# A change to a kernel

A Trainium2 kernel in Tile. Each change is traced through the code before it is run; then its result is given, and at the end why.

## The inputs

From the reference program:

~~~python
kernel_name = 'mk_conv_attn_hybrid_d2_conv_nchw128_5bd47a'
~~~

The reference program's inputs, by name, type and shape:

~~~text
x: float32 [16, 128, 64, 64]
L0_conv_W_in: float32 [128, 512]
L0_conv_conv_w: float32 [256, 4]
L0_conv_conv_b: float32 [256]
L0_conv_W_xproj: float32 [256, 40]
L0_conv_W_dt: float32 [8, 256]
L0_conv_b_dt: float32 [256]
L0_conv_A_log: float32 [256, 16]
L0_conv_D_param: float32 [256]
L0_conv_W_out: float32 [256, 128]
L1_attn_W_kv: float32 [2048, 128]
L1_attn_q_proj: float32 [8, 128]
L1_ffn_gate_w: float32 [64, 128]
L1_ffn_gate_b: float32 [64]
L1_ffn_weight1: float32 [64, 129, 512]
L1_ffn_weight2: float32 [64, 513, 128]
~~~

## The kernel

This version passes the check below. Parts that the changes do not touch are left out, as marked.

~~~python
from contextlib import ExitStack
import concourse.bass as bass
import concourse.tile as tile
from concourse import mybir
from concourse.masks import make_identity
from concourse._compat import with_exitstack
F32 = mybir.dt.float32
BF16 = mybir.dt.bfloat16
AF = mybir.ActivationFunctionType
ALU = mybir.AluOpType
PSUM = bass.MemoryType.PSUM
DRAM = bass.MemoryType.DRAM
P = 128
L = 512
NEG = -3.0e38
OFF = -1.0e30
EXP_LN = "natural_log_exp_and_others"
class InOrder:
    def __init__(self, tc, engine):
        self.tc, self.engine = tc, engine
    def __getattr__(self, name):
        f = getattr(self.engine, name)
        return lambda *args, **kw: self.tc.keep_in_program_order(f(*args, **kw))
def bc(ap, shape):
    return ap.to_broadcast(list(shape))
@with_exitstack
def conv_attn_hybrid(ctx: ExitStack, tc: tile.TileContext, x, w_in, conv_w, conv_b, w_xproj, w_dt, b_dt,
                     a_log, d_param, w_out, w_kv, q_proj, gate_w, gate_b, weight1, weight2, out):
    nc = tc.nc
    NB, C, HH, WW = x.shape
    T = HH * WW
    NBLK = T // L
    NCH = T // P
    DI = w_in.shape[1] // 2
    NH2 = DI // P
    R, N = w_dt.shape[0], a_log.shape[1]
    NX = R + 2 * N
    KC = conv_w.shape[1]
    HD = q_proj.shape[0]
    E = gate_w.shape[0]
    HID = weight1.shape[2]
    NHB = HID // P
    O = weight2.shape[2]
    GC = C // 32
# ... lines 45 to 47 left out
    dram = ctx.enter_context(tc.tile_pool(name="dram", bufs=1, space=DRAM))
    t1_d = dram.tile([NB, C, T], F32, name="t1_d")
    t2_d = dram.tile([NB, C, T], F32, name="t2_d")
    g_d = dram.tile([NB // 2, P, T], F32, name="g_d")
    o_d = dram.tile([NB, E, O], F32, name="o_d")
    const = ctx.enter_context(tc.tile_pool(name="const", bufs=1))
    ident = const.tile([P, P], F32, name="ident")
    make_identity(nc, ident)
    ones = const.tile([P, P], F32, name="ones")
    nc.gpsimd.memset(ones, 1.0)
    mean_w = const.tile([P, P], F32, name="mean_w")
    nc.gpsimd.memset(mean_w, 1.0 / C)
    eps = const.tile([P, 1], F32, name="eps")
    nc.gpsimd.memset(eps, 1e-5)
    with ExitStack() as st:
        wp = st.enter_context(tc.tile_pool(name="wp", bufs=1))
        ps = st.enter_context(tc.tile_pool(name="ps", bufs=3, space=PSUM))
        acc = st.enter_context(tc.tile_pool(name="acc", bufs=1, space=PSUM))
        yps = st.enter_context(tc.tile_pool(name="yps", bufs=1, space=PSUM))
        bps = st.enter_context(tc.tile_pool(name="bps", bufs=1, space=PSUM))
        PE, DVE, ACT, POOL, SP = (InOrder(tc, e) for e in (nc.tensor, nc.vector, nc.scalar, nc.gpsimd, nc.sync))
        cmat = wp.tile([P, P], F32, name="cmat")
        nc.vector.tensor_tensor(cmat, ident, mean_w, ALU.subtract)
        identb = wp.tile([P, P], BF16, name="identb")
        nc.vector.tensor_copy(identb, ident)
        maskb = wp.tile([P, P], BF16, name="maskb")
        gmat = wp.tile([P, P], F32, name="gmat")
# ... lines 75 to 80 left out
        wc = wp.tile([P, KC, DI], F32, name="wc")
        wz = wp.tile([P, DI], F32, name="wz")
        wx = wp.tile([P, NH2, NX], F32, name="wx")
        wdt = wp.tile([R, DI], F32, name="wdt")
        wo = wp.tile([P, NH2, C], F32, name="wo")
        a_neg = wp.tile([P, NH2, N], F32, name="a_neg")
        cb = wp.tile([P, NH2], F32, name="cb")
        bdt = wp.tile([P, NH2], F32, name="bdt")
        dpar = wp.tile([P, NH2], F32, name="dpar")
        wk = wp.tile([P, HD, P], F32, name="wk")
        wv = wp.tile([P, HD, P], F32, name="wv")
        q1 = wp.tile([P, 4, 2, 32], F32, name="q1")
        e1 = wp.tile([P, L // P * 4, 2, 32], F32, name="e1")
        lh = [wp.tile([P, L], F32, name=f"lh{u}") for u in range(2)]
        rh = wp.tile([P, 4, L], F32, name="rh")
        carry = wp.tile([P, L // P, P], F32, name="carry")
        negc = wp.tile([P, 1], F32, name="negc")
        nc.vector.memset(negc, NEG)
        nc.vector.memset(q1, 0.0)
        nc.vector.memset(e1, 0.0)
        nc.vector.memset(carry, 0.0)
        for u in range(2):
            nc.vector.memset(lh[u], 0.0)
            nc.vector.memset(lh[u][64 * u : 64 * u + 32, :], -1.0)
            nc.vector.tensor_scalar(lh[u][64 * u : 64 * u + 32, :], lh[u][64 * u : 64 * u + 32, :],
                                    ident[64 * u : 64 * u + 32, 64 * u + 4 : 64 * u + 5], None, ALU.mult)
        nc.vector.memset(rh, 0.0)
        for x in range(4):
            nc.vector.tensor_copy(rh[:, x, :], bc(ident[:, x : x + 1], [P, L]))
        for x in range(4):
            nc.vector.tensor_copy(rh[64:, x, :], bc(ident[64:, 64 + x : 65 + x], [64, L]))
# ... lines 112 to 122 left out
        with tc.tile_pool(name="prep", bufs=1) as prep:
            mask = prep.tile([P, P], F32, name="mask")
# ... lines 125 to 128 left out
            wxs = prep.tile([P, DI], F32, name="wxs")
            nc.sync.dma_start(wxs, w_in[:, :DI])
            cw = prep.tile([P, DI, KC], F32, name="cw")
# ... lines 132 to 134 left out
            qn = prep.tile([HD, P], F32, name="qn")
            nc.sync.dma_start(qn, q_proj)
            qt_ps = ps.tile([P, L], F32, tag="ps", name="qt_ps")
            nc.tensor.transpose(qt_ps[:, :HD], qn, ident[:HD, :HD])
            for g in range(2):
                nc.vector.tensor_copy(q1[:, :, g, g], qt_ps[:, 4 * g : 4 * g + 4])
            kvn = prep.tile([P, HD, 2, C], F32, name="kvn")
            nc.sync.dma_start(kvn, w_kv.rearrange("(h d two) c -> d h two c", h=HD, two=2))
            for j, dst in ((0, wk), (1, wv)):
                for g in range(HD // 4):
                    tp = ps.tile([P, 4, P], F32, tag="ps", name="kvt_ps")
# ... lines 146 to 148 left out
        xp = st.enter_context(tc.tile_pool(name="xp", bufs=1))
        xsp = st.enter_context(tc.tile_pool(name="xsp", bufs=2))
        xbp = st.enter_context(tc.tile_pool(name="xbp", bufs=2))
        mp = st.enter_context(tc.tile_pool(name="mp", bufs=2))
        m1 = st.enter_context(tc.tile_pool(name="m1", bufs=1))
        dap = st.enter_context(tc.tile_pool(name="dap", bufs=13))
        hp_ = st.enter_context(tc.tile_pool(name="hp", bufs=2))
        bcp = st.enter_context(tc.tile_pool(name="bcp", bufs=5))
        tmp = st.enter_context(tc.tile_pool(name="tmp", bufs=6))
        vp_ = st.enter_context(tc.tile_pool(name="vp", bufs=2))
        a1 = st.enter_context(tc.tile_pool(name="a1", bufs=1))
        stp = st.enter_context(tc.tile_pool(name="stp", bufs=2))
        bcd = st.enter_context(tc.tile_pool(name="bcd", bufs=3, space=DRAM))
        NK = NB * NBLK
        blocks, gn, res, att = {}, {}, {}, {}
        def load_exp():
            tc.keep_in_program_order(nc.scalar.preload_act_table_set(EXP_LN))
        def softplus(out_, in_, bias):
            ACT.activation(out_, in_, AF.Softplus, bias=bias)
        def bank(name):
            return ps.tile([P, L], F32, tag="ps", name=name)
        def short(name):
            return tmp.tile([P, L], F32, tag="tmp", name=name)
        def gn_load(b, i):
            if i == 0:
                gn[b] = dict(stats=stp.tile([P, NBLK, 6], F32, tag="stats", name="stats"))
            t = short("xs")
            SP.dma_start(t, x_f[b, :, bass.ts(i, L)])
            gn[b]["t"] = t
        def gn_stats(b, i):
            DVE.bn_stats(gn[b]["stats"][:, i, :], gn[b]["t"])
        def gn_end(b):
            mv = stp.tile([P, 2], F32, tag="mv", name="mv")
# ... lines 182 to 184 left out
            gs = stp.tile([P, 4], F32, tag="gs", name="gs")
# ... lines 186 to 195 left out
        def load_block(k):
            b, i = divmod(k, NBLK)
            t = xbp.tile([P, KC - 1 + L], F32, tag="xb", name="xb")
            if i == 0:
                POOL.memset(t[:, : KC - 1], 0.0)
                SP.dma_start(t[:, KC - 1 :], x_f[b, :, :L])
            else:
                SP.dma_start(t, x_f[b, :, i * L - (KC - 1) : (i + 1) * L])
            blocks[k] = dict(k=k, b=b, i=i, xb=t)
        def norm_block(k):
            w = blocks[k]
            t, gs = w["xb"], gn[w["b"]]["gs"]
            t = t[:, KC - 1 :] if w["i"] == 0 else t
            ACT.activation(t, t, AF.Identity, bias=gs[:, 1:2], scale=gs[:, 3:4])
        def conv(k, a):
            w = blocks[k]
            pt = w[f"xs{a}"] = bank("xs_ps")
            for t in range(KC):
                PE.matmul(pt, wc[:, t, bass.ts(a, P)], w["xb"][:, t : t + L], start=(t == 0), stop=(t == KC - 1))
        def conv_silu(k):
            w = blocks[k]
            xc = w["xc"] = mp.tile([P, NH2, L], F32, tag="xc", name="xc")
            for a in range(NH2):
                ACT.activation(xc[:, a, :], w[f"xs{a}"], AF.Silu, bias=cb[:, a : a + 1])
        def gate_silu(k):
            w = blocks[k]
            z = w["z"] = m1.tile([P, NH2, L], F32, tag="z", name="z")
            for a in range(NH2):
                pt = bank("z_ps")
                PE.matmul(pt, wz[:, bass.ts(a, P)], w["xb"][:, KC - 1 :], start=True, stop=True)
                ACT.activation(z[:, a, :], pt, AF.Silu)
        def xproj(k):
            w = blocks[k]
            pt = bank("dbl_ps")
            for a in range(NH2):
                PE.matmul(pt[:NX, :], wx[:, a, :], w["xc"][:, a, :], start=(a == 0), stop=(a == NH2 - 1))
            dbl = w["dbl"] = m1.tile([NX, L], F32, tag="dbl", name="dbl")
            ACT.copy(dbl, pt[:NX, :])
        def store_bc(k):
            w = blocks[k]
            w["bcs"] = bcd.tile([2 * N, L], F32, tag="bcs", name="bcs")
            SP.dma_start(w["bcs"], w["dbl"][R:, :])
        def delta(k):
            w = blocks[k]
            d = w["delta"] = mp.tile([P, NH2, L], F32, tag="delta", name="delta")
            for a in range(NH2):
                pt = bank("dt_ps")
                PE.matmul(pt, wdt[:, bass.ts(a, P)], w["dbl"][:R, :], start=True, stop=True)
                softplus(d[:, a, :], pt, bdt[:, a : a + 1])
        def delta_x(k):
            w = blocks[k]
            du = w["du"] = m1.tile([P, NH2, L], F32, tag="du", name="du")
            DVE.tensor_tensor(du, w["delta"], w["xc"], ALU.mult)
        def skip(k):
            xc = blocks[k]["xc"]
            for a in range(NH2):
                ACT.activation(xc[:, a, :], xc[:, a, :], AF.Copy, scale=dpar[:, a : a + 1])
        def load_bc(k, n):
            w = blocks[k]
            t = w["bc", n] = bcp.tile([P, 2, L], F32, tag="bc", name="bct")
            SP.dma_start(t, w["bcs"][n : n + N + 1 : N, :].partition_broadcast(P))
        def decay(k, n):
            w = blocks[k]
            da = w["da", n] = dap.tile([P, NH2, L], F32, tag="da", name="da")
            for a in range(NH2):
                ACT.activation(da[:, a, :], w["delta"][:, a, :], AF.Exp, scale=a_neg[:, a, n : n + 1])
        def product(k, n):
            w = blocks[k]
            bx = w["bx"] = bps.tile([P, NH2, L], F32, tag="bx", name="bx")
            DVE.tensor_tensor(bx, w["du"], bc(w["bc", n][:, 0:1, :], [P, NH2, L]), ALU.mult)
        def scan(k, n, between):
            w = blocks[k]
            b, i = w["b"], w["i"]
            if n == 0 and i == 0:
                gn[b]["state"] = stp.tile([P, N, NH2], F32, tag="state", name="state")
            bt, da, bx = w.pop(("bc", n)), w["da", n], w.pop("bx")
            h = w["h", n] = hp_.tile([P, NH2, L], F32, tag="h", name="h")
# ... lines 273 to 278 left out
        def keep_state(k, n):
            w = blocks[k]
            h = w.pop(("h", n))
            if w["i"] < NBLK - 1:
                POOL.tensor_copy(gn[w["b"]]["state"][:, n, :], h[:, :, L - 1])
        def add_y(k, n):
            w = blocks[k]
            if n < 0:
                w["y"] = yps.tile([P, L // P, DI], F32, tag="y", name="y_ps")
                src = w["xc"]
            else:
                src = w.pop(("da", n))
            for c in range(L // P):
                for a in range(NH2):
                    PE.matmul(w["y"][:, c, bass.ts(a, P)], src[:, a, bass.ts(c, P)], ident,
                              start=(n < 0 and c % 2 == 0 and a == 0), stop=(n == N - 1),
                              is_transpose=True, skip_group_check=True)
        def take_y(k):
            w = blocks[k]
            yt = w["yt"] = a1.tile([P, L // P, DI], F32, tag="wm", name="yt", bufs=2)
            for c in range(0, L // P, 2):
                ACT.copy(yt[:, c : c + 2, :], w["y"][:, c : c + 2, :])
        def turn_y(k):
            w = blocks[k]
            for a in range(NH2):
                yb = w[f"yb{a}"] = bank("yb_ps")
                for c in range(L // P):
                    PE.transpose(yb[:, bass.ts(c, P)], w["yt"][:, c, bass.ts(a, P)], ident)
        def gate(k):
            w = blocks[k]
            for a in range(NH2):
                DVE.tensor_tensor(w["z"][:, a, :], w[f"yb{a}"], w["z"][:, a, :], ALU.mult)
        def tokens_of(w):
            J = L // HH
            return res[w["b"]].rearrange("p (i j) -> p j i", j=WW)[:, w["i"] * J : (w["i"] + 1) * J, :]
        def out_proj(k):
            w = blocks[k]
            w["o"] = bank("o_ps")
            for a in range(NH2):
                PE.matmul(w["o"], wo[:, a, :], w["z"][:, a, :], start=(a == 0), stop=(a == NH2 - 1 and w["i"] == 0))
            if w["i"]:
                PE.matmul(w["o"].rearrange("p (j i) -> p j i", j=L // HH), ident, tokens_of(w), start=False, stop=True)
        def load_residual(b, part):
            if part == 0:
                res[b] = xp.tile([P, T], F32, tag="xt", name="xt")
            SP.dma_start(res[b][:, bass.ts(part, T // 4)], x_f[b, :, bass.ts(part, T // 4)])
        def store_residual(b, part):
            SP.dma_start(t1_d[b, :, bass.ts(part, T // 4)], res[b][:, bass.ts(part, T // 4)])
        def set_aside(k):
            w = blocks[k]
            o = short("o")
            ACT.copy(o, w["o"])
            w["o"] = o
        def add_aside(k):
            w = blocks.pop(k)
            xv = tokens_of(w)
            DVE.tensor_tensor(xv, xv, w["o"].rearrange("p (j i) -> p j i", j=L // HH), ALU.add)
        def put_back(k):
            w = blocks.pop(k)
            ACT.copy(tokens_of(w), w["o"].rearrange("p (j i) -> p j i", j=L // HH))
        def load_x(m):
            b, i = divmod(m, NBLK)
            s = att.setdefault(m, {})
            s["x"] = xsp.tile([P, L], F32, tag="xs1", name="xs1")
            SP.dma_start(s["x"], t1_d[b, :, bass.ts(i, L)])
        def ln_center(m):
            s = att[m]
            s["cen"] = bank("cen_ps")
            PE.matmul(s["cen"], cmat, s.pop("x"), start=True, stop=True)
        def ln_square(m):
            s = att[m]
            s["sq"] = short("sq")
            ACT.activation(s["sq"], s["cen"], AF.Square)
        def ln_var(m):
            s = att[m]
            s["var"] = bank("var_ps")
            PE.matmul(s["var"], mean_w, s.pop("sq"), start=True, stop=True)
        def ln_scale(m):
            s = att[m]
            s["rstd"] = short("rstd")
            ACT.activation(s["rstd"], s.pop("var"), AF.Ln, bias=eps)
            ACT.activation(s["rstd"], s["rstd"], AF.Exp, scale=-0.5)
        def ln_apply(m):
            s = att[m]
            s["xn"] = a1.tile([P, L], F32, tag="xn", name="xn", bufs=2)
            DVE.tensor_tensor(s["xn"], s.pop("cen"), s.pop("rstd"), ALU.mult)
        def key(m, h):
            s = att[m]
            kp = bank("k_ps")
            PE.matmul(kp, wk[:, h, :], s["xn"], start=True, stop=True)
            s["kt", h] = short("kt")
            ACT.activation(s["kt", h], kp, AF.Silu)
        def score(m, g):
            s = att[m]
            if g == 0:
                s["s"] = acc.tile([P, L], F32, tag="acc", name="s_ps")
            for j in range(4):
                PE.matmul(s["s"][32 * j : 32 * j + 32, :], q1[:, j, g, :], s.pop(("kt", 4 * g + j)),
                          start=(g == 0), stop=(g == 1))
        def score_max(m):
            b, i = divmod(m, NBLK)
            s = att[m]
            if i == 0:
                gn[b]["mx"] = stp.tile([P, 1], F32, tag="mx0", name="mx0")
                gn[b]["den"] = stp.tile([P, 1], F32, tag="den0", name="den0")
            s["e"] = a1.tile([P, L], F32, tag="e", name="e", bufs=2)
            mx = s["mx"] = a1.tile([P, L], F32, tag="mx", name="mx")
            DVE.tensor_tensor_scan(mx, bc(negc, [P, L]), s["s"], NEG if i == 0 else gn[b]["mx"], ALU.max, ALU.max)
            DVE.tensor_copy(gn[b]["mx"], mx[:, L - 1 : L])
            DVE.tensor_tensor(s["e"], s["s"], mx, ALU.subtract)
        def spread_weights(m):
            s = att[m]
            for u in range(2):
                for q in range(2):
                    r = 64 * u + 32 * q
                    SP.dma_start(lh[u][64 * u + 2 * q : 64 * u + 2 * q + 2, :], s["e"][r : r + 2, :])
        def score_exp(m):
            s = att[m]
            s["w"] = short("w")
            ACT.activation(s["w"], s["e"], AF.Exp)
        def score_sum(m):
            b, i = divmod(m, NBLK)
            s = att[m]
            DVE.tensor_tensor_scan(s["mx"], bc(ones[:, 0:1], [P, L]), s["w"], 0.0 if i == 0 else gn[b]["den"],
                                   ALU.mult, ALU.add)
            DVE.tensor_copy(gn[b]["den"], s["mx"][:, L - 1 : L])
        def turn_weights(m):
            s = att[m]
            et = bank("et_ps")
            w = s.pop("w")
            for c in range(L // P):
                PE.transpose(et[:, bass.ts(c, P)], w[:, bass.ts(c, P)], ident)
            etv = et.rearrange("p (n q) -> p n q", q=32)[:, :, 0:2]
            ACT.copy(e1.rearrange("p n g q -> p n (g q)")[:, :, 0::33], etv)
        def score_log(m):
            s = att[m]
            ACT.activation(s["mx"], s["mx"], AF.Ln)
            ACT.activation(s["e"], s["mx"], AF.Exp, scale=-1.0)
        def spread_log(m):
            s = att[m]
            mx = s.pop("mx")
            for u in range(2):
                for q in range(2):
                    r = 64 * u + 32 * q
                    SP.dma_start(rh[64 * u + 4 : 64 * u + 5, 2 * q : 2 * q + 2, :], mx[r : r + 2, :])
        def value(m, c, g):
            s = att[m]
            if g == 0:
                s["v", c] = vp_.tile([P, HD, P], F32, tag="v", name="v")
            hs = bass.ts(g, 4)
            vp = ps.tile([P, 4, P], F32, tag="ps", name="v_ps")
            PE.matmul(vp.rearrange("p h d -> p (h d)"), s["xn"][:, bass.ts(c, P)],
                      wv[:, hs, :].rearrange("p h d -> p (h d)"), start=True, stop=True)
            ACT.activation(s["v", c][:, hs, :], vp, AF.Silu)
        def weights(m, c):
            s = att[m]
            wm = s["wm", c] = a1.tile([P, 2, 2, 2, P], F32, tag="wm", name="wm", bufs=2)
            for u in range(2):
                rp = bank("w_ps")
                PE.matmul(rp, identb, bc(maskb.unsqueeze(1), [P, 4, P]), start=True, stop=False)
                PE.matmul(rp, lh[u][:, bass.ts(c, P)], rh[:, :, bass.ts(c, P)],
                          start=False, stop=True)
                ACT.activation(wm[:, u].rearrange("p q g t -> p (q g t)"), rp, AF.Exp)
        def attend(m, c):
            s = att[m]
            if c % 2 == 0:
                s["o"] = acc.tile([P, L], F32, tag="acc", name="ao_ps")
            cols, v, wm = bass.ts(c % 2, P), s.pop(("v", c)), s.pop(("wm", c))
            for h in range(HD):
                g, j = divmod(h, 4)
                PE.matmul(s["o"][:, cols], v[:, h, :], wm[:, j // 2, j % 2, g, :], start=(c % 2 == 0 and h == 0),
                          stop=(h == HD - 1), skip_group_check=True)
            cp = s["cp", c] = bank("carry_ps")
            for g in range(2):
                for j in range(4):
                    PE.matmul(cp[32 * j : 32 * j + 32, :P], e1[:, 4 * c + j, g, :], v[:, 4 * g + j, :],
                              start=(g == 0), stop=(g == 1))
        def carry_on(m, c):
            s = att[m]
            cp = s.pop(("cp", c))
            if m % NBLK == 0 and c == 0:
                DVE.tensor_copy(carry[:, 0, :], cp[:, :P])
            else:
                DVE.tensor_tensor(carry[:, c, :], carry[:, (c - 1) % 4, :], cp[:, :P], ALU.add)
        def attend_before(m, c):
            s = att[m]
            if m % NBLK or c:
                PE.matmul(s["o"][:, bass.ts(c % 2, P)], carry[:, (c - 1) % 4, :], s["e"][:, bass.ts(c, P)], start=False,
                          stop=True, skip_group_check=True)
        def finish(m, half):
            b, i = divmod(m, NBLK)
            s = att[m] if half == 0 else att.pop(m)
            xs = s["x"][:, bass.ts(half, L // 2)]
            DVE.scalar_tensor_tensor(xs, s["o"][:, : L // 2], 1.0 / HD, xs, ALU.mult, ALU.add)
            SP.dma_start(t2_d[b, :, i * L + half * (L // 2) : i * L + (half + 1) * (L // 2)], xs)
        LAG = NBLK + 1
        LEAD, LEAD_BC = 8, 3
        order = [(k, n) for k in range(NK) for n in range(N)]
        made = 0
        def decays(k, n, count, lead=LEAD):
            nonlocal made
            for _ in range(count):
                if made < len(order) and made <= k * N + n + lead and order[made][0] in blocks \
                        and "delta" in blocks[order[made][0]]:
                    decay(*order[made])
                    made += 1
# ... lines 485 to 505 left out
        for k in range(NK + LAG + 1):
# ... lines 507 to 515 left out
            def between(n):
                if n == 6 and m is not None:
                    score_sum(m)
                if n == 15 and nxt is not None:
                    delta_x(nxt)
            def beside(n):
                if n == 0:
                    if mp_ is not None:
                        attend_before(mp_, 1)
                    if prev is not None:
# ... lines 526 to 580 left out
                if n == 7:
                    if mp_ is not None:
                        attend_before(mp_, 3)
                    if nxt is not None:
                        conv(nxt, 1)
                    decays(k, n, 2)
                    if m is not None:
                        score_log(m)
                    if nxt is not None:
                        conv_silu(nxt)
                    if mp_ is not None:
                        carry_on(mp_, 3)
                if n == 8:
# ... lines 594 to 598 left out
                    if nxt is not None:
                        xproj(nxt)
                    if m is not None:
                        value(m, 0, 1)
                if n == 9:
                    if cur is not None:
# ... lines 605 to 607 left out
                if n == 10:
                    if mn is not None:
                        ln_center(mn)
                        ln_square(mn)
                    if nxt is not None:
                        delta(nxt)
                    if mn is not None:
                        ln_var(mn)
                    load_exp()
                if n == 11:
                    if mn is not None:
                        ln_scale(mn)
                if n == 12:
                    if mn is not None:
                        ln_apply(mn)
                    if m is not None:
                        weights(m, 0)
                if n == 13:
                    if i == 1 and prev is not None:
                        add_aside(prev)
                    if m is not None:
                        weights(m, 1)
                        attend(m, 0)
                        attend_before(m, 0)
                if n == 14:
                    if m is not None:
                        attend(m, 1)
                        carry_on(m, 0)
                if n == 15:
                    if stat is not None:
                        gn_stats(*stat)
                    if m is not None:
                        carry_on(m, 1)
            for n in range(N):
# ... lines 642 to 656 left out
                if n == 4 and m is not None:
                    spread_weights(m)
# ... lines 659 to 662 left out
                if n == 8 and m is not None:
                    spread_log(m)
                if n == 8 and nxt is not None:
                    store_bc(nxt)
                if n == 8 and mn is not None:
# ... lines 668 to 676 left out
    ff = ctx.enter_context(tc.tile_pool(name="ff", bufs=1))
    pooled = ff.tile([P, E, 32], F32, name="pooled")
    nc.gpsimd.memset(pooled, 0.0)
    with ExitStack() as st:
        PE, DVE, ACT, POOL, SP = (InOrder(tc, e) for e in (nc.tensor, nc.vector, nc.scalar, nc.gpsimd, nc.sync))
        CB = L // P
        NG = CB * 2
        LATE = 12
        AHEAD = 5
        xps = st.enter_context(tc.tile_pool(name="rxps", bufs=2, space=PSUM))
        lps = st.enter_context(tc.tile_pool(name="rlps", bufs=1, space=PSUM))
        sps = st.enter_context(tc.tile_pool(name="rsps", bufs=1, space=PSUM))
        acc = st.enter_context(tc.tile_pool(name="racc", bufs=1, space=PSUM))
        big = st.enter_context(tc.tile_pool(name="big", bufs=2))
        tsp = st.enter_context(tc.tile_pool(name="tsp", bufs=12))
        xnp = st.enter_context(tc.tile_pool(name="xnp", bufs=LATE + 3))
        rp_ = st.enter_context(tc.tile_pool(name="rp", bufs=2))
        def bank():
            return sps.tile([P, CB, P], F32, tag="s", name="s_ps")
        cmat = rp_.tile([P, P], F32, name="cmat2", bufs=1)
        DVE.tensor_tensor(cmat, ident, mean_w, ALU.subtract)
        gn = rp_.tile([E, C], F32, name="gn", bufs=1)
        SP.dma_start(gn, gate_w)
        gb = rp_.tile([P, 1], F32, name="gb", bufs=1)
# ... lines 701 to 704 left out
        gt = rp_.tile([P, E], F32, name="gt", bufs=1)
# ... lines 706 to 708 left out
        gtc = rp_.tile([P, E], F32, name="gtc", bufs=1)
        DVE.tensor_copy(gtc, gc_ps[:, 0, :E])
        tc.keep_in_program_order(nc.scalar.preload_act_table_set(EXP_LN))
        NIT = NB // 2 * NBLK
        blk, pair = {}, {}
        def load_tokens(it):
            p, i = divmod(it, NBLK)
            w = blk[it] = {}
            w["t"] = [tsp.tile([P, L], F32, tag="t", name="t") for _ in range(2)]
            for j in range(2):
                SP.dma_start(w["t"][j], t2_d[2 * p + j, :, bass.ts(i, L)])
        def turn(it):
            w = blk[it]
            w["x"] = xps.tile([P, CB, 2, P], F32, tag="x", name="x_ps")
            for c in range(CB):
                for j in range(2):
                    PE.transpose(w["x"][:, c, j, :], w["t"][j][:, bass.ts(c, P)], ident)
        def logits(it):
            w = blk[it]
            w["l"] = lps.tile([P, NG, E], F32, tag="l", name="l_ps")
            for c in range(CB):
                for j in range(2):
                    PE.matmul(w["l"][:, 2 * c + j, :], w["t"][j][:, bass.ts(c, P)], gtc, start=True, stop=True)
            w.pop("t")
        def stats(it):
            w = blk[it]
            s6 = rp_.tile([P, NG, 6], F32, tag="s6", name="s6")
            mv = w["mv"] = rp_.tile([P, NG, 2], F32, tag="mv2", name="mv2")
            for g in range(NG):
                DVE.bn_stats(s6[:, g, :], w["x"][:, g // 2, g % 2, :])
            for g in range(NG):
                DVE.bn_aggr(mv[:, g, :], s6[:, g, :])
        def scales(it):
            w = blk[it]
            mv = w["mv"]
            rs = w["rs"] = rp_.tile([P, NG], F32, tag="rs", name="rs", bufs=3)
            ACT.activation(rs, mv[:, :, 1], AF.Ln, bias=eps)
            ACT.activation(rs, rs, AF.Exp, scale=-0.5)
        def shifts(it):
            w = blk[it]
            nm = w["nm"] = rp_.tile([P, NG], F32, tag="nm", name="nm", bufs=3)
            DVE.scalar_tensor_tensor(nm, w.pop("mv")[:, :, 0], -1.0, w["rs"], ALU.mult, ALU.mult)
        def scale_logits(it):
            w = blk[it]
            w["ls"] = rp_.tile([P, NG, E], F32, tag="ls", name="ls")
            DVE.tensor_tensor(w["ls"], w.pop("l"), bc(w["rs"].unsqueeze(2), [P, NG, E]), ALU.mult)
        def turn_logits(it):
            p, i = divmod(it, NBLK)
            w = blk[it]
            if i == 0:
                pair[p] = dict(lg=big.tile([P, T], F32, tag="lg", name="lg"),
                               top4=rp_.tile([P, NBLK // 2, 8], F32, tag="top4", name="top4"))
            ls = w.pop("ls").rearrange("p g e -> p (g e)")
            lp = bank()
            for c in range(CB):
                PE.transpose(lp[:, c, :], ls[:, bass.ts(c, P)], ident)
            ACT.activation(pair[p]["lg"][:, bass.ts(i, L)], lp.rearrange("p c t -> p (c t)"), AF.Identity, bias=gb)
        def normed(it):
            w = blk[it]
            x, rs, nm = w.pop("x"), w.pop("rs"), w.pop("nm")
            xn = w["xn"] = xnp.tile([P, CB, 2, P], F32, tag="xn", name="xn2")
            for g in range(NG):
                ACT.activation(xn[:, g // 2, g % 2, :], x[:, g // 2, g % 2, :], AF.Identity, bias=nm[:, g : g + 1],
                               scale=rs[:, g : g + 1])
        def largest_of(it):
            p, i = divmod(it, NBLK)
            if i % 2:
                DVE.max(pair[p]["top4"][:, i // 2, :], pair[p]["lg"][:, bass.ts(i // 2, 2 * L)])
        def choose(p, part):
            w = pair[p]
            if part == 0:
                top = rp_.tile([P, 8], F32, tag="top", name="top")
                DVE.max(top, w["top4"].rearrange("p a b -> p (a b)"))
                neg = rp_.tile([P, 1], F32, tag="neg", name="neg")
                DVE.tensor_scalar(neg, top[:, 0:1], -1.0, None, ALU.mult)
                w["g"] = big.tile([P, T], F32, tag="g", name="g")
                w["den"] = rp_.tile([P, 1], F32, tag="sden", name="sden")
                ACT.activation(w["g"], w["lg"], AF.Exp, bias=neg, accum_out=w["den"])
                w["rep"] = big.tile([P, T], F32, tag="rep", name="rep", bufs=1)
# ... lines 788 to 796 left out
        def turn_chosen(it):
            p, i = divmod(it, NBLK)
            w = blk[it]
            gp = bank()
            for c in range(CB):
                PE.transpose(gp[:, c, :], pair[p]["g"][:, i * L + c * P : i * L + (c + 1) * P], ident)
            w["gt"] = rp_.tile([P, CB, P], F32, tag="gT", name="gT")
            ACT.copy(w["gt"], gp)
        def pool_chosen(it):
            p, i = divmod(it, NBLK)
            w = blk.pop(it)
            if i == 0:
                pair[p]["pl"] = acc.tile([P, L], F32, tag="pl", name="pl")
# ... lines 810 to 814 left out
            if i == NBLK - 1:
                ps = pair[p]["ps"] = rp_.tile([P, P], F32, tag="pls", name="pls")
                ACT.copy(ps, pl[:, :P])
        def turn_pooled(p):
            tp = acc.tile([P, L], F32, tag="plt", name="plt")
            PE.transpose(tp[:, :P], pair.pop(p)["ps"], ident)
            DVE.tensor_copy(pooled[:, :, 2 * p : 2 * p + 2], tp[:, :P].rearrange("p (j e) -> p e j", j=2))
# ... lines 822 to 850 left out
    with ExitStack() as st:
        ps = st.enter_context(tc.tile_pool(name="eps", bufs=2, space=PSUM))
        wpool = st.enter_context(tc.tile_pool(name="ew", bufs=4))
        ep = st.enter_context(tc.tile_pool(name="ep", bufs=1))
        hp = st.enter_context(tc.tile_pool(name="hp", bufs=2))
        EG = 4
        b1n = ep.tile([E, HID], F32, name="b1n")
        nc.sync.dma_start(b1n, weight1[:, C, :])
        b2n = ep.tile([E, O], F32, name="b2n")
        nc.sync.dma_start(b2n, weight2[:, HID, :])
        sel = ep.tile([E, E, 32], F32, name="sel")
        nc.vector.tensor_copy(sel, bc(ident[:E, :E].unsqueeze(2), [E, E, 32]))
        for e0 in range(0, E, EG):
            w1 = wpool.tile([P, EG, HID], F32, tag="w1", name="w1")
            nc.sync.dma_start(w1, weight1[e0 : e0 + EG, :C, :].rearrange("e c h -> c e h"))
            w2 = wpool.tile([P, EG, NHB, O], F32, tag="w2", name="w2")
            for e in range(EG):
                nc.sync.dma_start(w2[:, e], weight2[e0 + e, :HID, :].rearrange("(k p) o -> p k o", p=P))
            hps = ps.tile([P, HID], F32, tag="hps", name="hps")
# ... lines 870 to 874 left out
            hs = hp.tile([P, HID], F32, tag="hs", name="hs")
            nc.scalar.activation(hs, hps, AF.Gelu)
            tps = ps.tile([P, NHB, P], F32, tag="tps", name="tps")
            for k in range(NHB):
                nc.tensor.transpose(tps[:, k, :], hs[:, bass.ts(k, P)], ident)
            ht = hp.tile([P, NHB, P], F32, tag="ht", name="ht")
            nc.vector.tensor_copy(ht, tps)
            ops = ps.tile([P, O], F32, tag="ops", name="ops")
# ... lines 883 to 888 left out
            os_ = hp.tile([P, O], F32, tag="os", name="os")
# ... lines 890 to 892 left out
    with ExitStack() as st:
        ps = st.enter_context(tc.tile_pool(name="cps", bufs=4, space=PSUM))
        cp = st.enter_context(tc.tile_pool(name="cp", bufs=2))
        for pr in range(NB // 2):
            on = cp.tile([P, O], F32, tag="on", name="on")
            nc.sync.dma_start(on, o_d[2 * pr : 2 * pr + 2].rearrange("b e o -> (b e) o"))
            g = cp.tile([P, T], F32, tag="g", name="gc")
            nc.sync.dma_start(g, g_d[pr])
            for j in range(2):
                b = 2 * pr + j
                t = cp.tile([P, T], F32, tag=f"t{j}", name=f"tc{j}")
                nc.sync.dma_start(t, t2_d[b])
                rows = slice(j * E, (j + 1) * E)
                for i in range(NBLK):
                    sl = bass.ts(i, L)
                    fp = ps.tile([P, L], F32, tag="ps", name="f_ps")
# ... lines 909 to 911 left out
_INS = ["x", "L0_conv_W_in", "L0_conv_conv_w", "L0_conv_conv_b", "L0_conv_W_xproj", "L0_conv_W_dt", "L0_conv_b_dt",
        "L0_conv_A_log", "L0_conv_D_param", "L0_conv_W_out", "L1_attn_W_kv", "L1_attn_q_proj", "L1_ffn_gate_w",
        "L1_ffn_gate_b", "L1_ffn_weight1", "L1_ffn_weight2"]
def kernel(**inputs):
# ... lines 916 to 922 left out
    for name in _INS:
        a = _np.ascontiguousarray(inputs[name])
        arrays[f"in_{name}_dram"] = a
        args.append(nc.dram_tensor(f"in_{name}_dram", a.shape, _mybir.dt.from_np(a.dtype), kind="ExternalInput").ap())
    args.append(nc.dram_tensor("out_0_dram", inputs["x"].shape, _mybir.dt.float32, kind="ExternalOutput").ap())
# ... lines 928 to 932 left out
~~~

## The check

Each version is built for the chip and then run in the instruction-level simulator with its race detector on. The run must end, and the outputs must be finite and agree with the reference within bounds. A version can fail by a data race, a semaphore race, a deadlock, NaN or inf, wrong values, a read of memory that it has not written, or a refusal by the build. The simulator fills memory that was never written with NaN and refuses most reads of bytes that still belong to an earlier tile. Tile gives a tile its slot at its first write; tiles of one tag take their slots in the order in which the code first writes them, while other ready work may be reordered; a deadlock over slots is found when the kernel is built.

## Change 1, to the kernel above

~~~diff
--- before.py
+++ after.py
@@ -30,6 +30,7 @@
     NB, C, HH, WW = x.shape
     T = HH * WW
     NBLK = T // L
+    CB = L // P
     NCH = T // P
     DI = w_in.shape[1] // 2
     NH2 = DI // P
@@ -89,10 +90,11 @@
         dpar = wp.tile([P, NH2], F32, name="dpar")
         wk = wp.tile([P, HD, P], F32, name="wk")
         wv = wp.tile([P, HD, P], F32, name="wv")
-        q1 = wp.tile([P, 4, 2, 32], F32, name="q1")
-        e1 = wp.tile([P, L // P * 4, 2, 32], F32, name="e1")
-        lh = [wp.tile([P, L], F32, name=f"lh{u}") for u in range(2)]
-        rh = wp.tile([P, 4, L], F32, name="rh")
+        q1 = wp.tile([P, 4, 2, CB, 32], F32, name="q1")
+        e1 = wp.tile([P, CB * 4, 2, 32], F32, name="e1")
+        lh = [wp.tile([P, L], BF16, name=f"lh{u}") for u in range(2)]
+        rh = wp.tile([P, 4, L], BF16, name="rh")
+        off = wp.tile([P, CB], F32, name="off")
         carry = wp.tile([P, L // P, P], F32, name="carry")
         negc = wp.tile([P, 1], F32, name="negc")
         nc.vector.memset(negc, NEG)
@@ -101,14 +103,20 @@
         nc.vector.memset(carry, 0.0)
         for u in range(2):
             nc.vector.memset(lh[u], 0.0)
-            nc.vector.memset(lh[u][64 * u : 64 * u + 32, :], -1.0)
-            nc.vector.tensor_scalar(lh[u][64 * u : 64 * u + 32, :], lh[u][64 * u : 64 * u + 32, :],
-                                    ident[64 * u : 64 * u + 32, 64 * u + 4 : 64 * u + 5], None, ALU.mult)
+            nc.vector.tensor_reduce(negc, ident[:, 64 * u + 12 : 64 * u + 15], mybir.AxisListType.X, ALU.add)
+            nc.vector.tensor_scalar(lh[u], lh[u], negc, None, ALU.subtract)
         nc.vector.memset(rh, 0.0)
         for x in range(4):
-            nc.vector.tensor_copy(rh[:, x, :], bc(ident[:, x : x + 1], [P, L]))
-        for x in range(4):
-            nc.vector.tensor_copy(rh[64:, x, :], bc(ident[64:, 64 + x : 65 + x], [64, L]))
+            for u in range(2):
+                rows = slice(64 * u, 64 * u + 64)
+                nc.vector.tensor_reduce(negc[rows, :], ident[rows, 64 * u + 3 * x : 64 * u + 3 * x + 3],
+                                        mybir.AxisListType.X, ALU.add)
+            nc.vector.tensor_scalar(rh[:, x, :], rh[:, x, :], negc, None, ALU.subtract)
+        for c in range(CB):
+            nc.vector.tensor_reduce(negc, ident.rearrange("p (j r) -> p r j", r=32)[:, c : c + 6 : 5, :],
+                                    mybir.AxisListType.XY, ALU.add)
+            nc.vector.tensor_scalar(off[:, c : c + 1], negc, 1.0, -OFF, ALU.subtract, ALU.mult)
+        nc.vector.memset(negc, NEG)
         nc.sync.dma_start(wz, w_in[:, DI:])
         nc.sync.dma_start(wx, w_xproj.rearrange("(a p) j -> p a j", p=P))
         nc.sync.dma_start(wdt, w_dt)
@@ -137,7 +145,8 @@
             qt_ps = ps.tile([P, L], F32, tag="ps", name="qt_ps")
             nc.tensor.transpose(qt_ps[:, :HD], qn, ident[:HD, :HD])
             for g in range(2):
-                nc.vector.tensor_copy(q1[:, :, g, g], qt_ps[:, 4 * g : 4 * g + 4])
+                for c in range(CB):
+                    nc.vector.tensor_copy(q1[:, :, g, c, 5 * g + c], qt_ps[:, 4 * g : 4 * g + 4])
             kvn = prep.tile([P, HD, 2, C], F32, name="kvn")
             nc.sync.dma_start(kvn, w_kv.rearrange("(h d two) c -> d h two c", h=HD, two=2))
             for j, dst in ((0, wk), (1, wv)):
@@ -234,7 +243,7 @@
         def store_bc(k):
             w = blocks[k]
             w["bcs"] = bcd.tile([2 * N, L], F32, tag="bcs", name="bcs")
-            SP.dma_start(w["bcs"], w["dbl"][R:, :])
+            ACT.dma_start(w["bcs"], w["dbl"][R:, :])
         def delta(k):
             w = blocks[k]
             d = w["delta"] = mp.tile([P, NH2, L], F32, tag="delta", name="delta")
@@ -372,55 +381,86 @@
             s = att[m]
             if g == 0:
                 s["s"] = acc.tile([P, L], F32, tag="acc", name="s_ps")
-            for j in range(4):
-                PE.matmul(s["s"][32 * j : 32 * j + 32, :], q1[:, j, g, :], s.pop(("kt", 4 * g + j)),
-                          start=(g == 0), stop=(g == 1))
+            kt = [s.pop(("kt", 4 * g + j)) for j in range(4)]
+            for c in range(CB):
+                for j in range(4):
+                    PE.matmul(s["s"][32 * j : 32 * j + 32, :P], q1[:, j, g, c, :], kt[j][:, bass.ts(c, P)],
+                              start=(g == 0 and c == 0), stop=(g == 1 and c == CB - 1))
+        def from_chunks(m, what, local, first, op0, op1, data):
+            b, i = divmod(m, NBLK)
+            last = stp.tile([P, 32], F32, tag=f"last_{what}", name=f"last_{what}")
+            DVE.transpose(last, local[:, P - 32 :])
+            z = stp.tile([P, 32], F32, tag=f"z_{what}", name=f"z_{what}")
+            if i == 0:
+                DVE.memset(z[:, 0:10:5], first)
+            else:
+                DVE.tensor_copy(z[:, 0:10:5], gn[b][what][:, 4:14:5])
+            gn[b][what] = z
+            for g in range(2):
+                DVE.tensor_tensor_scan(z[:, 5 * g + 1 : 5 * g + 5], bc(data[:, 0:1], [P, CB]),
+                                       last[:, 5 * g : 5 * g + 4], z[:, 5 * g : 5 * g + 1], op0, op1)
+            back = stp.tile([P, 32], F32, tag=f"back_{what}", name=f"back_{what}")
+            DVE.transpose(back, z)
+            return back[:, 31:32]
         def score_max(m):
-            b, i = divmod(m, NBLK)
-            s = att[m]
-            if i == 0:
-                gn[b]["mx"] = stp.tile([P, 1], F32, tag="mx0", name="mx0")
-                gn[b]["den"] = stp.tile([P, 1], F32, tag="den0", name="den0")
-            s["e"] = a1.tile([P, L], F32, tag="e", name="e", bufs=2)
-            mx = s["mx"] = a1.tile([P, L], F32, tag="mx", name="mx")
-            DVE.tensor_tensor_scan(mx, bc(negc, [P, L]), s["s"], NEG if i == 0 else gn[b]["mx"], ALU.max, ALU.max)
-            DVE.tensor_copy(gn[b]["mx"], mx[:, L - 1 : L])
-            DVE.tensor_tensor(s["e"], s["s"], mx, ALU.subtract)
-        def spread_weights(m):
-            s = att[m]
+            s = att[m]
+            mx = a1.tile([P, P], F32, tag="mx", name="mx")
+            DVE.tensor_tensor_scan(mx, bc(negc, [P, P]), s["s"][:, :P], NEG, ALU.max, ALU.max)
+            before = from_chunks(m, "max", mx, NEG, ALU.max, ALU.max, negc)
+            x = s["x2"] = a1.tile([P, 2, P], F32, tag="x2", name="x2")
+            DVE.scalar_tensor_tensor(x[:, 0, :], mx, before, s["s"][:, :P], ALU.max, ALU.subtract)
+        def score_exp(m):
+            s = att[m]
+            s["w"] = a1.tile([P, P], F32, tag="w", name="w")
+            ACT.activation(s["w"], s["x2"][:, 0, :], AF.Exp, scale=-1.0)
+        def score_sum(m):
+            s = att[m]
+            s["sum"] = a1.tile([P, P], F32, tag="sum", name="sum")
+            DVE.tensor_tensor_scan(s["sum"], bc(ones[:, 0:1], [P, P]), s["w"], 0.0, ALU.mult, ALU.add)
+            s["before"] = from_chunks(m, "sum", s["sum"], 0.0, ALU.mult, ALU.add, ones)
+        def turn_weights(m):
+            s = att[m]
+            et = bank("et_ps")
+            PE.transpose(et[:, :P], s.pop("w"), ident)
+            src = et[:, :P].rearrange("p (j r) -> p r j", r=32)
+            dst = e1.rearrange("p (c j) g q -> p c j g q", j=4)
+            for g in range(2):
+                ACT.copy(dst[:, :, :, g, 5 * g : 5 * g + 4],
+                         bc(src[:, 5 * g : 5 * g + 4, :].unsqueeze(3), [P, CB, 4, CB]))
+        def score_log(m):
+            s = att[m]
+            x = s["x2"]
+            ACT.activation(x[:, 1, :], s.pop("sum"), AF.Ln, bias=s.pop("before"))
+            s["parts"] = a1.tile([P, 3, 2, P], BF16, tag="parts", name="parts")
+            ACT.copy(s["parts"][:, 0], x)
+        def inverse(m):
+            s = att[m]
+            s["e"] = a1.tile([P, CB, P], F32, tag="e", name="e", bufs=2)
+            for c in range(CB):
+                ACT.activation(s["e"][:, c, :], s["x2"][:, 1, :], AF.Exp, bias=off[:, c : c + 1], scale=-1.0)
+        def split_rest(m):
+            s = att[m]
+            DVE.tensor_tensor(s["x2"], s["x2"], s["parts"][:, 0], ALU.subtract)
+        def split_second(m):
+            s = att[m]
+            ACT.copy(s["parts"][:, 1], s["x2"])
+        def split_third(m):
+            s = att[m]
+            DVE.tensor_tensor(s["parts"][:, 2], s.pop("x2"), s["parts"][:, 1], ALU.subtract)
+        def store_parts(m):
+            s = att[m]
+            s["pd"] = bcd.tile([P, 3, 2, P], BF16, tag="pd", name="pd")
+            SP.dma_start(s["pd"], s.pop("parts"))
+        def spread_parts(m):
+            s = att[m]
+            pd = s.pop("pd").rearrange("p t w s -> t w p s")
             for u in range(2):
-                for q in range(2):
-                    r = 64 * u + 32 * q
-                    SP.dma_start(lh[u][64 * u + 2 * q : 64 * u + 2 * q + 2, :], s["e"][r : r + 2, :])
-        def score_exp(m):
-            s = att[m]
-            s["w"] = short("w")
-            ACT.activation(s["w"], s["e"], AF.Exp)
-        def score_sum(m):
-            b, i = divmod(m, NBLK)
-            s = att[m]
-            DVE.tensor_tensor_scan(s["mx"], bc(ones[:, 0:1], [P, L]), s["w"], 0.0 if i == 0 else gn[b]["den"],
-                                   ALU.mult, ALU.add)
-            DVE.tensor_copy(gn[b]["den"], s["mx"][:, L - 1 : L])
-        def turn_weights(m):
-            s = att[m]
-            et = bank("et_ps")
-            w = s.pop("w")
-            for c in range(L // P):
-                PE.transpose(et[:, bass.ts(c, P)], w[:, bass.ts(c, P)], ident)
-            etv = et.rearrange("p (n q) -> p n q", q=32)[:, :, 0:2]
-            ACT.copy(e1.rearrange("p n g q -> p n (g q)")[:, :, 0::33], etv)
-        def score_log(m):
-            s = att[m]
-            ACT.activation(s["mx"], s["mx"], AF.Ln)
-            ACT.activation(s["e"], s["mx"], AF.Exp, scale=-1.0)
-        def spread_log(m):
-            s = att[m]
-            mx = s.pop("mx")
-            for u in range(2):
-                for q in range(2):
-                    r = 64 * u + 32 * q
-                    SP.dma_start(rh[64 * u + 4 : 64 * u + 5, 2 * q : 2 * q + 2, :], mx[r : r + 2, :])
+                for x in range(4):
+                    r = 64 * u + 32 * (x // 2) + 5 * (x % 2)
+                    SP.dma_start(lh[u][64 * u + 3 * x : 64 * u + 3 * x + 3, :].rearrange("t (c s) -> t c s", s=P),
+                                 pd[:, 0, r : r + CB, :])
+                    SP.dma_start(rh[64 * u + 12 : 64 * u + 15, x, :].rearrange("t (c s) -> t c s", s=P),
+                                 pd[:, 1, r : r + CB, :])
         def value(m, c, g):
             s = att[m]
             if g == 0:
@@ -463,7 +503,7 @@
         def attend_before(m, c):
             s = att[m]
             if m % NBLK or c:
-                PE.matmul(s["o"][:, bass.ts(c % 2, P)], carry[:, (c - 1) % 4, :], s["e"][:, bass.ts(c, P)], start=False,
+                PE.matmul(s["o"][:, bass.ts(c % 2, P)], carry[:, (c - 1) % 4, :], s["e"][:, c, :], start=False,
                           stop=True, skip_group_check=True)
         def finish(m, half):
             b, i = divmod(m, NBLK)
@@ -514,14 +554,21 @@
             stat = divmod(k + 1 + NBLK, NBLK)
             stat = stat if stat[0] < NB else None
             def between(n):
-                if n == 6 and m is not None:
-                    score_sum(m)
+                if m is not None:
+                    if n == 6:
+                        score_sum(m)
+                    if n == 8:
+                        split_rest(m)
+                    if n == 9:
+                        split_third(m)
                 if n == 15 and nxt is not None:
                     delta_x(nxt)
             def beside(n):
                 if n == 0:
                     if mp_ is not None:
+                        carry_on(mp_, 0)
                         attend_before(mp_, 1)
+                        carry_on(mp_, 1)
                     if prev is not None:
                         add_y(prev, N - 2)
                     if m is not None:
@@ -583,9 +630,11 @@
                         attend_before(mp_, 3)
                     if nxt is not None:
                         conv(nxt, 1)
+                    if m is not None:
+                        score_log(m)
                     decays(k, n, 2)
                     if m is not None:
-                        score_log(m)
+                        inverse(m)
                     if nxt is not None:
                         conv_silu(nxt)
                     if mp_ is not None:
@@ -598,46 +647,45 @@
                         value(m, 0, 0)
                     if nxt is not None:
                         xproj(nxt)
+                        store_bc(nxt)
                     if m is not None:
                         value(m, 0, 1)
                 if n == 9:
+                    if m is not None:
+                        split_second(m)
+                    if mn is not None:
+                        ln_center(mn)
+                        ln_square(mn)
                     if cur is not None:
                         gate_silu(cur)
                     if m is not None:
                         value(m, 1, 0), value(m, 1, 1)
                 if n == 10:
                     if mn is not None:
-                        ln_center(mn)
-                        ln_square(mn)
+                        ln_var(mn)
                     if nxt is not None:
                         delta(nxt)
-                    if mn is not None:
-                        ln_var(mn)
                     load_exp()
-                if n == 11:
                     if mn is not None:
                         ln_scale(mn)
                 if n == 12:
                     if mn is not None:
                         ln_apply(mn)
-                    if m is not None:
-                        weights(m, 0)
                 if n == 13:
                     if i == 1 and prev is not None:
                         add_aside(prev)
                     if m is not None:
+                        weights(m, 0)
                         weights(m, 1)
+                if n == 14:
+                    if m is not None:
                         attend(m, 0)
                         attend_before(m, 0)
-                if n == 14:
-                    if m is not None:
-                        attend(m, 1)
-                        carry_on(m, 0)
                 if n == 15:
                     if stat is not None:
                         gn_stats(*stat)
                     if m is not None:
-                        carry_on(m, 1)
+                        attend(m, 1)
             for n in range(N):
                 if cur is not None:
                     product(cur, n)
@@ -654,17 +702,15 @@
                     between(n)
                 if cur is not None and n >= 2:
                     add_y(cur, n - 2)
-                if n == 4 and m is not None:
-                    spread_weights(m)
                 if 6 <= n <= 9 and i == 0 and prev is not None:
                     store_residual(b - 1, n - 6)
                 if 8 <= n <= 11 and i == 1 and cur is not None:
                     load_residual(b, n - 8)
-                if n == 8 and m is not None:
-                    spread_log(m)
-                if n == 8 and nxt is not None:
-                    store_bc(nxt)
-                if n == 8 and mn is not None:
+                if n == 9 and m is not None:
+                    store_parts(m)
+                if n == 11 and m is not None:
+                    spread_parts(m)
+                if n == 7 and mn is not None:
                     load_x(mn)
                 if n == 8 and stat is not None:
                     gn_load(*stat)
@@ -679,7 +725,6 @@
     nc.gpsimd.memset(pooled, 0.0)
     with ExitStack() as st:
         PE, DVE, ACT, POOL, SP = (InOrder(tc, e) for e in (nc.tensor, nc.vector, nc.scalar, nc.gpsimd, nc.sync))
-        CB = L // P
         NG = CB * 2
         LATE = 12
         AHEAD = 5
~~~

### Trace

1. The diff, in order.
- `CB` moves up to the top.
- `q1` becomes [P,4,2,CB,32]. `lh` and `rh` become BF16, `off` is new, and their constants are built with `tensor_reduce` into `negc`.
- The `q1` fill goes to column `5 * g + c`.
- `store_bc` issues from ACT and moves to beside(8).
- `score` writes 128 columns, with chunk c on row 32j+5g+c.
- `from_chunks` is new, with stp tags last, z and back for "max" and "sum" (bufs=2).
- `score_max`, `score_exp`, `score_sum`, `turn_weights` and `score_log` are rewritten over tiles mx, x2, w, sum and parts.
- `inverse`, the split functions, `store_parts` (DRAM tag pd) and `spread_parts` are new.
- `attend_before` reads `s["e"][:, c, :]`. The schedule slots move.

2. Constants. Is the sign right after the zero memset? `tensor_scalar(lh[u], lh[u], negc, None, ALU.subtract)` gives 0-1=-1 on rows 64u+12..14 and 0 elsewhere. `rh[:, x]` gets -1 on rows 64u+3x..+2. The product is therefore -(parts of x2 row 0) - (parts of the log), which is the score minus the maximum minus the log. Rows of the other u meet zeros in `lh`. `off`: the slice c:c+6:5 selects c and c+5, so (1-1)*1e30=0 on rows with p%32 in {c,c+5}, and -1e30 on the others. `negc` is set back to NEG by the last memset. These values are sound.

3. Space. `q1` grows by 3072 B, `lh` shrinks by 2048 and `rh` by 4096. In a1, mx shrinks by 1536 while x2 adds 1024, w 512, sum 512 and parts 1536, so +2048. The six small stp tags add 6*2*128=1536 B, less the removed ones. The net is about +0.5 KiB, small.

4. Score. For g=0, c=0 each j has `start` true, in its own quadrant, since outputs are at 32j. The Trainium skill's PSUM page says `first_mm` clears a bank only over the quadrants written, so the four j groups do not disturb each other. Rows 4 and 9..31 of each quadrant get zero weights and so the finite value 0. `s["s"][:, :P]` is fully written before the scan.

5. `from_chunks`, first trip (m=0, i=0, "max"). `DVE.transpose(last, local[:, P - 32:])` reads columns 96..127 of mx, all written by the scan. Row 32j+31 of `last` holds the chunk totals, with column q for row 32j+q. That is sound.

6. Who writes z? `DVE.memset(z[:, 0:10:5], first)` writes columns 0 and 5. The scan for g=0 writes `z[:, 1:5]`, and the scan for g=1 writes `z[:, 6:10]`. Together these are columns 0..9. The tile is `stp.tile([P, 32], ...)`, so columns 10..31 have no writer. Next comes `DVE.transpose(back, z)` with z whole, which reads all 32 columns. Does another line fill z earlier? z is created inside this function two statements before, and every line between is printed. None fills it. So 22 of the 32 columns are read unwritten.

7. Does the returned slice avoid them? `back[:, 31:32]` at row 32j+q takes z row 32j+31, column q. Rows q=10..31 take the unwritten columns. They are consumed at once: `DVE.scalar_tensor_tensor(x[:, 0, :], mx, before, ...)` runs over all 128 partitions. Even were the maximum to hide a NaN there, the "sum" call reads another unwritten z, and `AF.Ln, bias=s.pop("before")` adds it. `inverse` cannot mask it: -1e30 plus NaN stays NaN. `attend_before` contracts over all 128 rows of `s["e"]`, so zero times NaN enters each output column. The unused rows are not harmless.

8. Middle trip, i=1: z takes the second slot, and `tensor_copy(z[:, 0:10:5], gn[b][what][:, 4:14:5])` copies columns 4 and 9, which are the right carries. Columns 10..31 are unwritten again. At i=2 the first slot returns, and the earlier z did not write its columns 10..31 either. The last trip repeats this. No later trip heals the hole.

9. What lies under z the first time? The stp pool opens after xp, xsp, xbp, mp, dap (13 tiles of NH2*L*4 bytes) and more, well past what prep could have covered. Fresh bytes are likely, though the exact addresses are not printed. Either kind of content is illegitimate to read.

10. `turn_weights`: src [P,4,4] is broadcast to [P,4,4,4] and dst is `[:, :, :, g, 5g:5g+4]`. The shapes agree, with three free dimensions. The carry rows 32j+5g+q get equal weights, and `off` selects row c for chunk c. The layout is consistent.

11. `spread_parts`: r=64u+32(x//2)+5(x%2), with r up to 64+32+5+4=105, inside 128. pd[:,0,r:r+4,:] is [3,4,128] against 3 rows of `lh` viewed as [3,4,128]. Both sides are BF16, so there is no cast on SP, as the Trainium skill's DMA page requires. `e` is made by `inverse` at n=7, before `split_rest` at n=8 changes x2.

12. `split_third` in between(9) reads `parts[:, 1]`, written by `split_second` in beside(9). The call order of the two is in left-out lines and stays undecided. Moving `carry_on(mp_, 0)` and `(mp_, 1)` to the next trip keeps 0 before `attend_before(mp_, 1)` and 1 before later chunks.

13. Weighing. The chunk algebra, the layouts and the DMA shapes hold. The read of z columns 10..31 by `DVE.transpose(back, z)` happens in the first `score_max` on any schedule, before any output exists. Its symptom may also be named as NaN, since fresh bytes are filled with NaN, but the origin is a read of memory with no writer, on later trips too. The forecast is a failure by an unwritten read, with NaN as the next likely name.

Verdict before the run: it reads memory that it has not written, or goes out of bounds (chance of passing: 7 in 100).

### Result

The version read memory that it had not written, or went out of bounds.

~~~text
RuntimeError: Attempt to read data for sbuf tensor z_max_4075 (id: 601) accessed memory that's partially uninitialized
~~~

## Trying a fix

Step 6 found this fault. The tensor `z_max_4075` is the tile named `z_{what}` for "max", whose columns 10 to 31 `DVE.transpose(back, z)` reads unwritten. With a new `z` created in each call, a repair must give finite values to the whole tile, for "max" and "sum", on every block.

~~~diff
--- before.py
+++ after.py
@@ -392,7 +392,6 @@
             DVE.transpose(last, local[:, P - 32 :])
             z = stp.tile([P, 32], F32, tag=f"z_{what}", name=f"z_{what}")
-            if i == 0:
-                DVE.memset(z[:, 0:10:5], first)
-            else:
+            DVE.memset(z, first)
+            if i:
                 DVE.tensor_copy(z[:, 0:10:5], gn[b][what][:, 4:14:5])
             gn[b][what] = z
~~~

The memset covers all 32 columns before the carries and both scans, so the transpose reads only written bytes. Unused rows get NEG or 0.0: their difference stays 0, their sum positive and their logarithm finite. No tile or slot is added. The remaining risk is a hidden second fault, chiefly the order of `split_second` and `split_third`, which rests on left-out lines, or the later use of `carry`. A pass is likelier than not. Chance of passing: 77 in 100.

The patched version passed the check.

The run confirms that clearing all of z lets both calls of `from_chunks` pass; it was not run on a chip. The patch cures the fault and keeps the chunk layout; each call of `from_chunks` now clears its whole `z`. The forecast's "Unused rows get NEG or 0.0: their difference stays 0" is false for rows 4 and 9 of each 32: they get totals over all chunks, and their difference may exceed 0.

## Why change 1 failed

The deciding rule is the checker's: a Vector instruction may not read memory that was never written, and a Vector transpose reads its whole operand, whichever slice is used later. Before the change the carries lay in the `[P, 1]` tiles `mx0` and `den0`, and no transpose read them.

On a chip the unwritten columns would reach rows 10..31 of each 32 in `before`. Most of that is discarded: `turn_weights` copies only rows 5g to 5g+3 of each 32, and `off` drives `e` to 0 for finite logs. A negative leftover in the "sum" tile could still make `Ln` invalid, and 0 times NaN in `attend_before` would spoil results. That depends on leftover bytes, which the code does not fix; not run.

The trace in hindsight. Steps 6 and 7 decided it, with the right tile and columns. Two small slips do not affect the finding. Step 6 says z is "created inside this function two statements before" the transpose; four statements stand between: the `if`/`else`, `gn[b][what] = z`, the scan loop and the allocation of `back`. Step 11 says "r up to 64+32+5+4=105"; r reaches 101, the last row read is 104, and 105 is the slice end. Step 9 guessed that the bytes were fresh; the message's "uninitialized" agrees. Step 12 left the order of `split_second` and `split_third` to omitted lines; the patched version passes with those lines unchanged, so the simulator found that order sound.

To carry over. When a change fills only part of a tile, list the bytes written and compare them with all that each later instruction reads, such as the whole tile that a Vector transpose takes here. Then follow the unused rows into any later matmul that contracts over all partitions.
